# A change to a kernel

A Trainium2 kernel in raw Bass. Each change is traced through the code before it is run; then its result is given, and at the end why.

## The inputs

From the reference program:

~~~python
kernel_name = 'mk_dlrm_tower_d1_rec_r8_c8d6f2'
~~~

The reference program's inputs, by name, type and shape:

~~~text
r_gnn_feature: float32 [1024, 128]
ids: int32 [1024, 33]
tbl_0: float32 [1250, 128]
tbl_1: float32 [1000, 128]
tbl_2: float32 [125000, 128]
tbl_3: float32 [1250, 128]
tbl_4: float32 [1000, 128]
tbl_5: float32 [1250, 128]
tbl_6: float32 [1000, 128]
tbl_7: float32 [1000, 128]
tbl_8: float32 [12500, 128]
tbl_9: float32 [1000, 128]
tbl_10: float32 [1250, 128]
tbl_11: float32 [1000, 128]
tbl_12: float32 [1250, 128]
tbl_13: float32 [1250, 128]
tbl_14: float32 [1250, 128]
tbl_15: float32 [1000, 128]
tbl_16: float32 [1250, 128]
tbl_17: float32 [1250, 128]
tbl_18: float32 [12500, 128]
tbl_19: float32 [1000, 128]
tbl_20: float32 [1250, 128]
tbl_21: float32 [1000, 128]
tbl_22: float32 [1000, 128]
tbl_23: float32 [12500, 128]
tbl_24: float32 [1250, 128]
tbl_25: float32 [1250, 128]
tbl_26: float32 [12500, 128]
tbl_27: float32 [12500, 128]
tbl_28: float32 [1000, 128]
tbl_29: float32 [1000, 128]
tbl_30: float32 [1000, 128]
tbl_31: float32 [12500, 128]
tbl_32: float32 [12500, 128]
W_top1: float32 [384, 512]
b_top1: float32 [512]
W_top2: float32 [512, 256]
b_top2: float32 [256]
W_top3: float32 [256, 1]
L0_rec_attn_W: float32 [128, 128]
L0_rec_attn_b: float32 [128]
~~~

## The kernel

This version passes the check below. Lines that stand in the diff are not repeated here, as marked.

~~~python
import concourse.bass as bass
from concourse import mybir
from contextlib import ExitStack
BATCH, FIELDS, DIM, GNN = 1024, 33, 128, 128
VOCAB = [1250, 1000, 125000, 1250, 1000, 1250, 1000, 1000, 12500, 1000, 1250, 1000, 1250, 1250, 1250, 1000, 1250,
         1250, 12500, 1000, 1250, 1000, 1000, 12500, 1250, 1250, 12500, 12500, 1000, 1000, 1000, 12500, 12500]
HIDDEN1, HIDDEN2 = 512, 256
def dlrm_tower_kernel(nc, gnn_t, ids, tables, w_top1, b_top1, w_top2, b_top2, w_top3, attn_w_t, attn_b, out):
    fp32, fp32r, int32, uint32 = mybir.dt.float32, mybir.dt.float32r, mybir.dt.int32, mybir.dt.uint32
    ALU, ACT, AX = mybir.AluOpType, mybir.ActivationFunctionType, mybir.AxisListType
    P = 128
    TILES = BATCH // P
    SHIFTS = (FIELDS - 1) // 2
    PAIRS = SHIFTS * FIELDS
    HALF = PAIRS // 2
    WRAPPED = FIELDS + SHIFTS
    GROUPS, QUADS = 4, P // 4
    ITERS = QUADS // 2
    ROWS = 2 * GROUPS
    UNITS = ROWS // 2
    FINAL = 16
    FSTEPS = P // FINAL
    CHUNK = FINAL // 2
# ... lines 24 to 34 stand in the diff
        def sb(name, shape, dt=fp32):
            return ctx.enter_context(nc.sbuf_tensor(name, shape, dt))
        def sem(name):
# ... lines 38 to 46 stand in the diff
        zeros = sb("zeros", [P, GROUPS])
        weights = sb("weights", [P, FIELDS * (WRAPPED + 1)])
        weight_parts = sb("weight_parts", [P, FIELDS, PARTS], fp32r)
        weights_t = sb("weights_t", [P, EVEN, P], fp32r)
        field_parts = sb("field_parts", [P, 2, CHUNK, DIM], fp32r)
        weighted = sb("weighted", [P, FINAL, FIELDS])
# ... lines 53 to 58 stand in the diff
        w3 = sb("w3", [P, HIDDEN2 // P])
        b1 = sb("b1", [P, HIDDEN1 // P])
        b2 = sb("b2", [P, HIDDEN2 // P])
        neg_max = sb("neg_max", [P, 2])
# ... lines 63 to 69 stand in the diff
        index_loaded = sem("index_loaded")
        consts_loaded = sem("consts_loaded")
        tower_loaded = sem("tower_loaded")
        gathered = sem("gathered")
# ... lines 74 to 90 stand in the diff
        softmax_step = sem("softmax_step")
        parts_ready = sem("parts_ready")
        weights_filled = sem("weights_filled")
        weights_copied = sem("weights_copied")
        final_filled = sem("final_filled")
        final_multiplied = sem("final_multiplied")
        final_summed = sem("final_summed")
        ONE = 1
        fields_filled = sem("fields_filled")
        fields_copied = sem("fields_copied")
# ... lines 101 to 125 stand in the diff
                        for part, source in enumerate((raw_scratch, low_scratch, raw_scratch)):
                            src = source[bass.ds(P * T + FINAL * k + CHUNK * c, CHUNK), :, :]
                            dst = field_parts[part * FIELDS:(part + 1) * FIELDS, c, :, :].bitcast(fp32)
                            sp.dma_start(dst, src.rearrange("b j d -> j b d")).then_inc(parts_loaded[c], 16)
# ... lines 130 to 137 stand in the diff
                if has_prev:
                    load_parts(T - 1)
                if has_next:
                    store_rows(T + 1)
            load_index(0)
            sp.dma_start(attn_w[:, :], attn_w_t).then_inc(consts_loaded, 16)
            sp.dma_start(attn_bias[:, :], attn_b).then_inc(consts_loaded, 16)
            sp.dma_start(gnn[:, :], gnn_t).then_inc(consts_loaded, 16)
            sp.dma_start(w1[:, :, :], w_top1.rearrange("(k p) n -> p k n", p=P)).then_inc(tower_loaded, 16)
            sp.dma_start(w2[:, :, :], w_top2.rearrange("(k p) n -> p k n", p=P)).then_inc(tower_loaded, 16)
            sp.dma_start(w3[:, :], w_top3).then_inc(tower_loaded, 16)
            sp.dma_start(b1[:, :], b_top1).then_inc(tower_loaded, 16)
            sp.dma_start(b2[:, :], b_top2).then_inc(tower_loaded, 16)
            store_rows(0)
            tile(0, False, True)
# ... lines 153 to 160 stand in the diff
        def _(pool):
            def gather(T, f):
                if f == 0:
                    wait(pool, index_loaded, 16 * (T + 1))
                    if not (isinstance(T, int) and T == 0):
                        wait_apart(pool, (fields_filled, TGROUPS * T), (raw_stored, 16 * T),
                                   (low_made, LOW_PART_STEPS * T))
# ... lines 168 to 178 stand in the diff
                                      gnn[:, bass.ts(T, P)].rearrange("p (g t) -> p g t", g=GROUPS)
                                      [:, :, bass.ds(t, 1)].rearrange("p g o -> p (g o)")).then_inc(gnn_col_ready, 1)
# ... lines 181 to 193 stand in the diff
            nc.gpsimd.memset(zeros[:, :], 0.0)
            nc.gpsimd.memset(gnn_col[:, :, :, :], 0.0).then_inc(ident_zeroed, 1)
            pool.wait_ge(ident_zeroed, 2)
            nc.gpsimd.affine_select(out=ident[:, :], in_=ident[:, :], compare_op=ALU.not_equal, fill=1.0, base=0,
                                    pattern=[[-1, P]], channel_multiplier=1).then_inc(ident_made, 1)
            pool.wait_ge(consts_loaded, 48)
            tile(0, True)
            with pool.Fori(1, TILES - 1) as T:
                tile(T, True)
            tile(TILES - 1, False)
        @block.vector
        def _(dve):
            def wrap_fields(T):
                dve.wait_ge(fields_copied, TGROUPS * (T + 1))
                f = fields[:, bass.ds(T % 2, 1), :, :].rearrange("p o b f -> p (o b) f")
# ... lines 209 to 257 stand in the diff
                f = fields[:, bass.ds(T % 2, 1), bass.ds(FINAL * k, FINAL), 0:FIELDS].rearrange(
# ... lines 259 to 265 stand in the diff
                                        ALU.add).then_inc(final_summed, 1)
            def tile(T, has_prev, has_next):
# ... lines 268 to 311 stand in the diff
                act.wait_ge(neg_max_ready, T + 1)
                at = weights[:, :].rearrange("p (i w) -> p w i", w=WRAPPED + 1)[:, 1:1 + SHIFTS, :]
                nc.scalar.activation(at.rearrange("p (c k) i -> p c k i", c=2),
                                     scores_psum[:, :, 0:HALF].rearrange("p c (k i) -> p c k i", i=FIELDS),
                                     ACT.Exp, bias=neg_max[:, 1:2], accum_out=total[:, 0:1]).then_inc(exp_done, 1)
            def copy_weights(T, m):
                n = min(4, FIELDS - 4 * m)
                act.wait_ge(weights_filled, TGROUPS * T + m + 1)
                nc.scalar.activation(weights_t[0:PARTS, 4 * m:4 * m + n, :],
                                     side_psum[0:PARTS, m % 2, 0:n * P].rearrange("p (i b) -> p i b", b=P),
                                     ACT.Copy).then_inc(weights_copied, 1)
            def copy_fields(T, m):
                n = min(4, FIELDS - 4 * m)
                act.wait_ge(fields_filled, TGROUPS * T + m + 1)
# ... lines 326 to 417 stand in the diff
                    if not (isinstance(T, int) and T <= 1):
                        pe.wait_ge(final_multiplied, FSTEPS * (T - 1) + ONE)
                    else:
                        wait(pe, fields_copied, TGROUPS * T)
                elif m >= 2:
                    pe.wait_ge(fields_copied, TGROUPS * T + m - 1)
                for f in range(4 * m, min(4 * m + 4, FIELDS)):
                    last = nc.tensor.transpose(side_psum[:, m % 2, (f - 4 * m) * P:(f - 4 * m + 1) * P],
                                               rows[:, f, :], ident[:, :])
                last.then_inc(fields_filled, 1)
            def final(T, k):
                step = FSTEPS * T + k
                pe.wait_ge(weights_copied, TGROUPS * (T + 1))
                pe.wait_ge(final_multiplied, step + ONE)
                for c in range(2):
                    pe.wait_ge(parts_loaded[c], 48 * (step + 1))
                    for b in range(CHUNK):
                        at = weights_t[0:PARTS, :, bass.ds(FINAL * k + CHUNK * c + b, 1)].rearrange("p i o -> p (i o)")
# ... lines 436 to 512 stand in the diff
    from concourse.bass_utils import run_bass_kernel_spmd
    nc = bacc.Bacc("TRN2", target_bir_lowering=False, num_devices=1)
    arrays = {}
    def dram(name, array):
        array = np.ascontiguousarray(array)
        arrays[name] = array
        return nc.dram_tensor(name, array.shape, mybir.dt.from_np(array.dtype), kind="ExternalInput").ap()
    def columns(vector):
        return np.asarray(vector).reshape(-1, 128).T
    out = nc.dram_tensor("out", (BATCH, 1), mybir.dt.float32, kind="ExternalOutput").ap()
    dlrm_tower_kernel(
        nc,
        gnn_t=dram("gnn_t", np.asarray(inputs["r_gnn_feature"]).T),
        ids=dram("ids", inputs["ids"]),
        tables=[dram(f"tbl_{f}", inputs[f"tbl_{f}"]) for f in range(FIELDS)],
        w_top1=dram("w_top1", inputs["W_top1"]),
        b_top1=dram("b_top1", columns(inputs["b_top1"])),
        w_top2=dram("w_top2", inputs["W_top2"]),
        b_top2=dram("b_top2", columns(inputs["b_top2"])),
        w_top3=dram("w_top3", columns(inputs["W_top3"])),
        attn_w_t=dram("attn_w_t", np.asarray(inputs["L0_rec_attn_W"]).T),
        attn_b=dram("attn_b", np.asarray(inputs["L0_rec_attn_b"]).reshape(-1, 1)),
        out=out)
    got = run_bass_kernel_spmd(nc, [arrays], core_ids=[0])
    return got.results[0]["out"]
~~~

## The check

Each version is built for the chip and then run in the instruction-level simulator with its race detector on. The run must end, and the outputs must be finite and agree with the reference within bounds. A version can fail by a data race, a semaphore race, a deadlock, NaN or inf, wrong values, a read of memory that it has not written, or a refusal by the build. The simulator fills memory that was never written with NaN and refuses most reads of bytes that still belong to an earlier tile.

## Change 1, to the kernel above

~~~diff
--- before.py
+++ after.py
@@ -24,11 +24,13 @@
     EVEN = FIELDS + 1
     PARTS = 3 * FIELDS
     TGROUPS = (FIELDS + 3) // 4
-    LOW_PART_STEPS = 4
-    LOW_D = DIM // LOW_PART_STEPS
+    SPLIT = UNITS - 1
+    LOW_PART_STEPS = 3
+    LOW_FIELDS = FIELDS // LOW_PART_STEPS
+    STEP_SLOTS = 8
     U_WEIGHTS, U_FINAL, U_NEXT = 2, 3, 3 + FSTEPS
     GATHERS = FIELDS // U_NEXT
-    assert GATHERS * U_NEXT == FIELDS and U_NEXT + 1 + LOW_PART_STEPS == ITERS
+    assert GATHERS * U_NEXT == FIELDS and U_NEXT + 2 + LOW_PART_STEPS == ITERS
     low_scratch = nc.dram_tensor("low_scratch", (BATCH, FIELDS, DIM), fp32).ap()
     raw_scratch = nc.dram_tensor("raw_scratch", (BATCH, FIELDS, DIM), fp32).ap()
     with ExitStack() as ctx:
@@ -38,9 +40,11 @@
             return ctx.enter_context(nc.semaphore(name))
         index = sb("index", [P, FIELDS], int32)
         rows = sb("rows", [P, FIELDS, DIM])
-        low = sb("low", [P, FIELDS, DIM])
+        low = sb("low", [P, 2, LOW_FIELDS, DIM])
         fields = sb("fields", [P, 2, P, WRAPPED])
         inner = sb("inner", [P, UNITS, 2, PAIRS])
+        inner_high = sb("inner_high", [P, SPLIT, 2, PAIRS], fp32r)
+        inner_low = sb("inner_low", [P, SPLIT, 2, PAIRS], fp32r)
         fm = sb("fm", [P, 2, GROUPS, PAIRS])
         gnn = sb("gnn", [P, BATCH])
         gnn_col = sb("gnn_col", [P, 2, GROUPS, QUADS])
@@ -53,6 +57,8 @@
         attn_out = sb("attn_out", [P, BATCH])
         ident = sb("ident", [P, P])
         attn_w = sb("attn_w", [P, GNN])
+        attn_w_high = sb("attn_w_high", [P, GNN], fp32r)
+        attn_w_low = sb("attn_w_low", [P, GNN], fp32r)
         attn_bias = sb("attn_bias", [P, 1])
         w1 = sb("w1", [P, 3, HIDDEN1])
         w2 = sb("w2", [P, HIDDEN1 // P, HIDDEN2])
@@ -63,7 +69,7 @@
         total = sb("total", [P, 2])
         result = sb("result", [1, BATCH])
         h1 = fields[:, :, :, :].rearrange("p a b f -> p (a b f)")[:, 0:4 * BATCH].rearrange("p (m b) -> p m b", m=4)
-        h2 = low[:, :, :].rearrange("p f d -> p (f d)")[:, 0:2 * BATCH].rearrange("p (m b) -> p m b", m=2)
+        h2 = rows[:, :, :].rearrange("p f d -> p (f d)")[:, 0:2 * BATCH].rearrange("p (m b) -> p m b", m=2)
         main_psum = ctx.enter_context(nc.psum_tensor("main_psum", [P, 2, 2, 512], fp32))
         scores_psum = ctx.enter_context(nc.psum_tensor("scores_psum", [P, 2, 512], fp32))
         side_psum = ctx.enter_context(nc.psum_tensor("side_psum", [P, 2, 512], fp32))
@@ -74,17 +80,21 @@
         raw_stored = sem("raw_stored")
         low_stored = sem("low_stored")
         parts_loaded = [sem(f"parts_loaded{c}") for c in range(2)]
+        last_parts_loaded = [sem(f"last_parts_loaded{c}") for c in range(STEP_SLOTS)]
         stored = sem("stored")
         ident_zeroed = sem("ident_zeroed")
         ident_made = sem("ident_made")
         buffers_cleared = sem("buffers_cleared")
-        products_ready = sem("products_ready")
+        full_ready = sem("full_ready")
+        staged = sem("staged")
+        high_made = sem("high_made")
+        split_ready = sem("split_ready")
+        attn_w_split = sem("attn_w_split")
         main_done = sem("main_done")
         relu_done = sem("relu_done")
         gnn_col_cleared = sem("gnn_col_cleared")
         gnn_col_ready = sem("gnn_col_ready")
-        quad_scored = sem("quad_scored")
-        scores_ready = sem("scores_ready")
+        scored = sem("scored")
         max_ready = sem("max_ready")
         neg_max_ready = sem("neg_max_ready")
         exp_done = sem("exp_done")
@@ -101,25 +111,34 @@
         fields_wrapped = sem("fields_wrapped")
         low_masked = sem("low_masked")
         low_made = sem("low_made")
-        scaled = sem("scaled")
+        w1_summed = sem("w1_summed")
         layer_filled = sem("layer_filled")
         layer_copied = sem("layer_copied")
         waits_passed = sem("waits_passed")
         SOFTMAX_STEPS = 4
+        TOWER_COLUMNS = [slice(0, BATCH // 2), slice(BATCH // 2, BATCH - P), slice(BATCH - P, BATCH)]
+        TOWER_BANKS = (HIDDEN1 + HIDDEN2) // P + 1
+        step_banks = (side_psum, scores_psum)
+        def last_slot(slot):
+            if slot < 2:
+                return field_parts[:, slot, :, :]
+            buffer, at = ((inner_high, slot - 2) if slot < 5 else (inner_low, slot - 5))
+            flat = buffer[:, :, :, :].rearrange("p u r q -> p (u r q)")
+            return flat[:, CHUNK * DIM * at:CHUNK * DIM * (at + 1)].rearrange("p (b d) -> p b d", d=DIM)
         def wait(eng, semaphore, value):
             if not isinstance(value, int) or value > 0:
                 eng.wait_ge(semaphore, value)
         def wait_apart(eng, *waits):
             for semaphore, value in waits:
                 eng.wait_ge(semaphore, value)
-            eng.sem_inc(waits_passed, 1)
+                eng.sem_inc(waits_passed, 1)
         block = ctx.enter_context(nc.Block())
         @block.sync
         def _(sp):
             def load_index(T):
                 sp.dma_start(index[:, :], ids[bass.ts(T, P), :]).then_inc(index_loaded, 16)
             def load_parts(T):
-                wait_apart(sp, (raw_stored, 16 * (T + 1)), (low_stored, 16 * (T + 1)))
+                wait_apart(sp, (raw_stored, 16 * (T + 1)), (low_stored, 16 * LOW_PART_STEPS * (T + 1)))
                 with sp.Fori(0, FSTEPS) as k:
                     sp.wait_ge(final_filled, FSTEPS * T + k + ONE)
                     for c in range(2):
@@ -130,8 +149,11 @@
             def store_rows(T):
                 sp.wait_ge(gathered, 16 * FIELDS * (T + 1))
                 sp.dma_start(raw_scratch[bass.ts(T, P), :, :], rows[:, :, :]).then_inc(raw_stored, 16)
-                sp.wait_ge(low_made, LOW_PART_STEPS * (T + 1))
-                sp.dma_start(low_scratch[bass.ts(T, P), :, :], low[:, :, :]).then_inc(low_stored, 16)
+                for third in range(LOW_PART_STEPS):
+                    n = LOW_PART_STEPS * T + third
+                    wait_apart(sp, (low_made, n + 1))
+                    dst = low_scratch[bass.ts(T, P), LOW_FIELDS * third:LOW_FIELDS * (third + 1), :]
+                    sp.dma_start(dst, low[:, third % 2, :, :]).then_inc(low_stored, 16)
             def tile(T, has_prev, has_next):
                 if has_next:
                     load_index(T + 1)
@@ -153,8 +175,20 @@
             with sp.Fori(1, TILES - 1) as T:
                 tile(T, True, True)
             tile(TILES - 1, True, False)
-            load_parts(TILES - 1)
-            sp.wait_ge(layer_copied, 2 * 7)
+            T = TILES - 1
+            sp.wait_ge(raw_stored, 16 * TILES)
+            sp.wait_ge(low_stored, 16 * LOW_PART_STEPS * TILES)
+            sp.wait_ge(main_done, BATCH)
+            sp.wait_ge(final_filled, FSTEPS * T + ONE)
+            for chunk in range(2 * FSTEPS):
+                slot = chunk % STEP_SLOTS
+                if chunk >= STEP_SLOTS:
+                    sp.wait_ge(final_filled, FSTEPS * T + (chunk - STEP_SLOTS) // 2 + 1 + ONE)
+                for part, source in enumerate((raw_scratch, low_scratch, raw_scratch)):
+                    src = source[P * T + CHUNK * chunk:P * T + CHUNK * (chunk + 1), :, :]
+                    dst = last_slot(slot)[part * FIELDS:(part + 1) * FIELDS, :, :].bitcast(fp32)
+                    sp.dma_start(dst, src.rearrange("b j d -> j b d")).then_inc(last_parts_loaded[slot], 16)
+            sp.wait_ge(layer_copied, TOWER_BANKS * len(TOWER_COLUMNS))
             sp.dma_start(out.rearrange("b o -> o b"), result[:, :]).then_inc(stored, 16)
             sp.wait_ge(stored, 16)
         @block.gpsimd
@@ -168,11 +202,11 @@
                 nc.gpsimd.indirect_dma_start(
                     out=rows[:, f, :], out_offset=None, in_=tables[f],
                     in_offset=bass.IndirectOffsetOnAxis(ap=index[:, f:f + 1], axis=0)).then_inc(gathered, 16)
-            def set_column(T, t, s, first):
-                q = QUADS * T + t
+            def set_column(T, u, s, first=False):
+                t = 2 * u + s
                 before = QUADS - 2 + s if first else t - 2
-                if not isinstance(q, int) or q > 1:
-                    wait_apart(pool, (quad_scored, q - 1))
+                if not first or s == 0 and not (isinstance(T, int) and T == 0):
+                    wait_apart(pool, (scored, ITERS * T + (0 if first else u)))
                 nc.gpsimd.tensor_copy(gnn_col[:, s, :, bass.ds(before, 1)].rearrange("p g o -> p (g o)"),
                                       zeros[:, :]).then_inc(gnn_col_cleared, 1)
                 nc.gpsimd.tensor_copy(gnn_col[:, s, :, bass.ds(t, 1)].rearrange("p g o -> p (g o)"),
@@ -181,13 +215,13 @@
             def tile(T, has_next):
                 for u in range(U_NEXT):
                     for s in range(2):
-                        set_column(T, 2 * u + s, s, u == 0)
+                        set_column(T, u, s, u == 0)
                     if has_next:
                         for f in range(GATHERS * u, GATHERS * (u + 1)):
                             gather(T + 1, f)
                 with pool.Fori(U_NEXT, ITERS) as u:
                     for s in range(2):
-                        set_column(T, 2 * u + s, s, False)
+                        set_column(T, u, s)
             for f in range(FIELDS):
                 gather(0, f)
             nc.gpsimd.memset(ident[:, :], 0.0).then_inc(ident_zeroed, 1)
@@ -209,49 +243,77 @@
                 nc.vector.tensor_copy(f[:, :, FIELDS:WRAPPED], f[:, :, 0:SHIFTS]).then_inc(fields_wrapped, 1)
                 dve.wait_ge(fields_wrapped, T + 1)
             def product(T, u, n):
-                w = UNITS * ITERS * T + UNITS * u + n
                 t = 2 * u + n // 2
-                wait(dve, main_done, 2 * (w - UNITS + 1))
+                it = ITERS * T + u
+                if not (isinstance(it, int) and it == 0):
+                    if n == 0:
+                        dve.wait_ge(main_done, ROWS * (it - 1) + 2)
+                    else:
+                        dve.wait_ge(split_ready, SPLIT * (it - 1) + n)
                 start = (T % 2) * (P * WRAPPED) + (GROUPS // 2 * (n % 2) * QUADS + t) * WRAPPED
                 row = 2 * P * WRAPPED
                 left = bass.AP(fields, start, [[row, P], [QUADS * WRAPPED, 2], [0, SHIFTS], [1, FIELDS]])
                 right = bass.AP(fields, start + 1, [[row, P], [QUADS * WRAPPED, 2], [1, SHIFTS], [1, FIELDS]])
                 nc.vector.tensor_tensor(inner[:, n, :, :].rearrange("p r (k i) -> p r k i", k=SHIFTS), left, right,
-                                        ALU.mult).then_inc(products_ready, 1)
-            def iteration(T, u, step=None):
-                for n in range(UNITS):
-                    product(T, u, n)
-                    if n == 1 and step is not None:
-                        final(T - 1, step)
-            def make_low(T, quarter):
-                d = bass.ds(LOW_D * quarter, LOW_D)
-                n = LOW_PART_STEPS * T + quarter
-                nc.vector.tensor_scalar(low[:, :, d].bitcast(uint32), rows[:, :, d].bitcast(uint32), 0xFFFFF000,
-                                        None, ALU.bitwise_and).then_inc(low_masked, 1)
+                                        ALU.mult).then_inc(staged if n else full_ready, 1)
+            def remainder(T, u, n):
+                it = ITERS * T + u
+                dve.wait_ge(high_made, SPLIT * it + n)
+                nc.vector.tensor_tensor(inner_low[:, n - 1, :, :], inner[:, n, :, :],
+                                        inner_high[:, n - 1, :, :].bitcast(fp32), ALU.subtract).then_inc(split_ready, 1)
+            def iteration(T, u, between=()):
+                between = list(between) + [None] * 3
+                product(T, u, 0)
+                product(T, u, 1)
+                if between[0]:
+                    between[0]()
+                product(T, u, 2)
+                remainder(T, u, 1)
+                if between[1]:
+                    between[1]()
+                product(T, u, 3)
+                remainder(T, u, 2)
+                if between[2]:
+                    between[2]()
+                remainder(T, u, 3)
+            def make_low(T, third):
+                n = LOW_PART_STEPS * T + third
+                part = rows[:, LOW_FIELDS * third:LOW_FIELDS * (third + 1), :]
+                to = low[:, third % 2, :, :]
+                if third == 0:
+                    if not (isinstance(T, int) and T == 0):
+                        dve.wait_ge(low_stored, 16 * LOW_PART_STEPS * T)
+                elif third == 2:
+                    dve.wait_ge(low_stored, 16 * (n - 1))
+                nc.vector.tensor_scalar(to.bitcast(uint32), part.bitcast(uint32), 0xFFFFF000, None,
+                                        ALU.bitwise_and).then_inc(low_masked, 1)
                 dve.wait_ge(low_masked, n + 1)
-                nc.vector.tensor_tensor(low[:, :, d], rows[:, :, d], low[:, :, d], ALU.subtract).then_inc(low_made, 1)
-            def softmax(T):
-                square = weights[:, 0:FIELDS * WRAPPED].rearrange("p (i j) -> p i j", j=WRAPPED)
-                dve.wait_ge(scores_ready, T + 1)
+                nc.vector.tensor_tensor(to, part, to, ALU.subtract).then_inc(low_made, 1)
+            square = weights[:, 0:FIELDS * WRAPPED].rearrange("p (i j) -> p i j", j=WRAPPED)
+            def softmax_max(T):
+                dve.wait_ge(scored, ITERS * (T + 1))
                 nc.vector.tensor_reduce(neg_max[:, 0:1], scores_psum[:, :, 0:HALF], AX.XY, ALU.max).then_inc(max_ready, 1)
                 dve.wait_ge(max_ready, T + 1)
                 nc.vector.tensor_scalar(neg_max[:, 1:2], neg_max[:, 0:1], -1.0, None, ALU.mult).then_inc(neg_max_ready, 1)
+            def softmax_norm(T):
                 dve.wait_ge(exp_done, T + 1)
                 nc.vector.reciprocal(total[:, 1:2], total[:, 0:1]).then_inc(softmax_step, 1)
                 dve.wait_ge(softmax_step, SOFTMAX_STEPS * T + 1)
                 nc.vector.tensor_scalar(weights[:, 0:FIELDS * WRAPPED], weights[:, 0:FIELDS * WRAPPED], total[:, 1:2],
-                                        None, ALU.mult).then_inc(softmax_step, 1)
+                                        100.0, ALU.mult, ALU.mult).then_inc(softmax_step, 1)
                 dve.wait_ge(softmax_step, SOFTMAX_STEPS * T + 2)
                 nc.vector.tensor_copy(square[:, SHIFTS + 1:FIELDS, 0:SHIFTS],
                                       square[:, SHIFTS + 1:FIELDS, FIELDS:WRAPPED]).then_inc(softmax_step, 1)
+            def softmax_high(T):
                 dve.wait_ge(softmax_step, SOFTMAX_STEPS * T + 3)
                 nc.vector.tensor_copy(
                     weight_parts[:, :, 0:2 * FIELDS].rearrange("p i (c j) -> p i c j", c=2),
                     square[:, :, None, 0:FIELDS].to_broadcast([P, FIELDS, 2, FIELDS])).then_inc(softmax_step, 1)
+            def softmax_low(T):
                 dve.wait_ge(softmax_step, SOFTMAX_STEPS * T + 4)
                 nc.vector.tensor_tensor(weight_parts[:, :, 2 * FIELDS:PARTS], square[:, :, 0:FIELDS],
                                         weight_parts[:, :, 0:FIELDS].bitcast(fp32), ALU.subtract).then_inc(parts_ready, 1)
-            def final(T, k):
+            def final(T, k, banks=side_psum):
                 step = FSTEPS * T + k
                 dve.wait_ge(final_filled, step + 1 + ONE)
                 dve.wait_ge(final_summed, step + ONE)
@@ -259,7 +321,7 @@
                     "p o (c b) f -> p (o c) b f", c=2)
                 nc.vector.tensor_tensor(
                     weighted[:, :, :].rearrange("p (c b) f -> p c b f", c=2),
-                    side_psum[:, :, 0:CHUNK * EVEN].rearrange("p c (b f) -> p c b f", f=EVEN)[:, :, :, 0:FIELDS],
+                    banks[:, :, 0:CHUNK * EVEN].rearrange("p c (b f) -> p c b f", f=EVEN)[:, :, :, 0:FIELDS],
                     f, ALU.mult).then_inc(final_multiplied, 1)
                 dve.wait_ge(final_multiplied, step + 1 + ONE)
                 nc.vector.tensor_reduce(attn_out[:, bass.ds(P * T + FINAL * k, FINAL)], weighted[:, :, :], AX.X,
@@ -268,44 +330,54 @@
                 wrap_fields(T)
                 iteration(T, 0)
                 if has_prev:
-                    softmax(T - 1)
-                with dve.Fori(1, U_FINAL + 1) as u:
+                    softmax_max(T - 1)
+                    iteration(T, 1, (lambda: softmax_norm(T - 1), lambda: softmax_high(T - 1),
+                                     lambda: softmax_low(T - 1)))
+                else:
+                    iteration(T, 1)
+                with dve.Fori(2, U_FINAL + 1) as u:
                     iteration(T, u)
                 with dve.Fori(U_FINAL + 1, U_NEXT + 1) as u:
-                    iteration(T, u, u - (U_FINAL + 1) if has_prev else None)
+                    iteration(T, u, (lambda: final(T - 1, u - (U_FINAL + 1)),) if has_prev else ())
                 if has_prev:
                     wait_apart(dve, (weights_filled, TGROUPS * T))
                 if has_next:
-                    wait_apart(dve, (gathered, 16 * FIELDS * (T + 2)),
-                               (low_stored, 16 * (T + 1)))
-                with dve.Fori(U_NEXT + 1, ITERS) as u:
-                    iteration(T, u)
-                    if has_next:
-                        make_low(T + 1, u - (U_NEXT + 1))
+                    wait_apart(dve, (gathered, 16 * FIELDS * (T + 2)))
+                iteration(T, U_NEXT + 1)
+                for third in range(LOW_PART_STEPS):
+                    iteration(T, U_NEXT + 2 + third, (lambda: make_low(T + 1, third),) if has_next else ())
             dve.sem_inc(final_multiplied, ONE)
             dve.sem_inc(final_summed, ONE)
             nc.vector.memset(weights[:, :], 0.0)
             nc.vector.memset(weights_t[:, :, :].bitcast(fp32), 0.0).then_inc(buffers_cleared, 1)
+            dve.wait_ge(consts_loaded, 48)
+            nc.vector.tensor_copy(attn_w_high[:, :], attn_w[:, :]).then_inc(attn_w_split, 1)
+            dve.wait_ge(attn_w_split, 1)
+            nc.vector.tensor_tensor(attn_w_low[:, :], attn_w[:, :], attn_w_high[:, :].bitcast(fp32),
+                                    ALU.subtract).then_inc(attn_w_split, 1)
+            dve.wait_ge(tower_loaded, 80)
+            nc.vector.tensor_tensor(w1[:, 0, :], w1[:, 0, :], w1[:, 2, :], ALU.add).then_inc(w1_summed, 1)
             dve.wait_ge(gathered, 16 * FIELDS)
-            for quarter in range(LOW_PART_STEPS):
-                make_low(0, quarter)
+            for third in range(LOW_PART_STEPS):
+                make_low(0, third)
             tile(0, False, True)
             with dve.Fori(1, TILES - 1) as T:
                 tile(T, True, True)
             tile(TILES - 1, True, False)
-            softmax(TILES - 1)
-            with dve.Fori(0, FSTEPS) as k:
-                final(TILES - 1, k)
-            dve.wait_ge(final_summed, FSTEPS * TILES + ONE)
-            nc.vector.tensor_scalar(attn_out[:, :], attn_out[:, :], 100.0, None, ALU.mult).then_inc(scaled, 1)
+            softmax_max(TILES - 1)
+            softmax_norm(TILES - 1)
+            softmax_high(TILES - 1)
+            softmax_low(TILES - 1)
+            for k in range(FSTEPS):
+                final(TILES - 1, k, step_banks[k % 2])
         @block.scalar
         def _(act):
             def relu(T, u, b):
                 n = P * T + ROWS * u + b
                 s, g = b // GROUPS, b % GROUPS
                 act.wait_ge(main_done, n + 1)
-                if g == 0:
-                    wait(act, quad_scored, QUADS * T + 2 * u + s - 1)
+                if b == 0:
+                    wait(act, scored, ITERS * T + u)
                 nc.scalar.activation(fm[:, s, g, :].rearrange("p (c h) -> p c h", c=2), main_psum[:, b % 2, :, 0:HALF],
                                      ACT.Relu, bias=attn_bias[:, 0:1]).then_inc(relu_done, 1)
             def exponentials(T):
@@ -326,92 +398,117 @@
                 f = fields[:, bass.ds(T % 2, 1), :, 4 * m:4 * m + n].rearrange("p o b f -> p f (o b)")
                 nc.scalar.activation(f, side_psum[:, m % 2, 0:n * P].rearrange("p (f b) -> p f b", b=P),
                                      ACT.Copy).then_inc(fields_copied, 1)
-            def iteration(T, u, also=None, tile_of=None):
+            def high(T, u, n):
+                it = ITERS * T + u
+                act.wait_ge(staged, SPLIT * it + n)
+                if not (isinstance(it, int) and it == 0):
+                    act.wait_ge(main_done, ROWS * (it - 1) + 2 * (n + 1))
+                nc.scalar.activation(inner_high[:, n - 1, :, :], inner[:, n, :, :], ACT.Copy).then_inc(high_made, 1)
+            def iteration(T, u, also=None, last=False):
                 for b in range(ROWS):
+                    n = b // 2 + 3
+                    if b % 2 == 0 and n % UNITS != 0:
+                        if n < UNITS:
+                            high(T, u, n)
+                        elif not last:
+                            high(T, u + 1, n - UNITS)
                     relu(T, u, b)
                     if also:
-                        also(tile_of, b)
+                        also(b)
                 if also:
-                    also(tile_of, ROWS)
+                    also(ROWS)
             def tile(T, has_prev, has_next):
-                for b in range(ROWS):
-                    relu(T, 0, b)
-                    if b == GROUPS and has_prev:
+                def after_scores(b):
+                    if b == 2:
                         exponentials(T - 1)
+                iteration(T, 0, after_scores if has_prev else None)
                 iteration(T, 1)
-                iteration(T, U_WEIGHTS, copy_weights if has_prev else None, T - 1)
+                iteration(T, U_WEIGHTS, (lambda m: copy_weights(T - 1, m)) if has_prev else None)
                 with act.Fori(U_FINAL, U_NEXT) as u:
                     iteration(T, u)
                 if has_prev:
                     act.wait_ge(final_multiplied, FSTEPS * T + ONE)
-                if has_next:
-                    iteration(T, U_NEXT, copy_fields, T + 1)
-                else:
-                    iteration(T, U_NEXT)
-                with act.Fori(U_NEXT + 1, ITERS) as u:
+                iteration(T, U_NEXT, (lambda m: copy_fields(T + 1, m)) if has_next else None)
+                with act.Fori(U_NEXT + 1, ITERS - 1) as u:
                     iteration(T, u)
+                iteration(T, ITERS - 1, last=not has_next)
+            def tower(part, bank):
+                cols = TOWER_COLUMNS[part]
+                width = cols.stop - cols.start
+                jobs = [(h1[:, m, cols], b1[:, m:m + 1]) for m in range(HIDDEN1 // P)]
+                jobs += [(h2[:, m, cols], b2[:, m:m + 1]) for m in range(HIDDEN2 // P)]
+                for to, bias in jobs:
+                    act.wait_ge(layer_filled, bank + 1)
+                    nc.scalar.activation(to, main_psum[:, bank % 2, 0, 0:width], ACT.Relu,
+                                         bias=bias).then_inc(layer_copied, 1)
+                    bank += 1
+                act.wait_ge(layer_filled, bank + 1)
+                nc.scalar.activation(result[0:1, cols], main_psum[0:1, bank % 2, 0, 0:width],
+                                     ACT.Copy).then_inc(layer_copied, 1)
+                return bank + 1
             for m in range(TGROUPS):
                 copy_fields(0, m)
             act.wait_ge(consts_loaded, 48)
             act.wait_ge(buffers_cleared, 1)
+            high(0, 0, 1)
+            high(0, 0, 2)
             tile(0, False, True)
             with act.Fori(1, TILES - 1) as T:
                 tile(T, True, True)
             tile(TILES - 1, True, False)
             exponentials(TILES - 1)
+            act.wait_ge(tower_loaded, 80)
+            bank = tower(0, 0)
             for m in range(TGROUPS):
                 copy_weights(TILES - 1, m)
-            act.wait_ge(tower_loaded, 80)
-            n = 0
-            for half in range(2):
-                cols = slice(512 * half, 512 * half + 512)
-                for m in range(HIDDEN1 // P):
-                    act.wait_ge(layer_filled, n + 1)
-                    nc.scalar.activation(h1[:, m, cols], main_psum[:, n % 2, 0, :], ACT.Relu,
-                                         bias=b1[:, m:m + 1]).then_inc(layer_copied, 1)
-                    n += 1
-                for m in range(HIDDEN2 // P):
-                    act.wait_ge(layer_filled, n + 1)
-                    nc.scalar.activation(h2[:, m, cols], main_psum[:, n % 2, 0, :], ACT.Relu,
-                                         bias=b2[:, m:m + 1]).then_inc(layer_copied, 1)
-                    n += 1
-                act.wait_ge(layer_filled, n + 1)
-                nc.scalar.activation(result[0:1, cols], main_psum[0:1, n % 2, 0, :], ACT.Copy).then_inc(layer_copied, 1)
-                n += 1
+            bank = tower(1, bank)
+            tower(2, bank)
         @block.tensor
         def _(pe):
             def main(T, u, b):
                 n = P * T + ROWS * u + b
-                if b % 2 == 0:
-                    pe.wait_ge(products_ready, UNITS * ITERS * T + UNITS * u + b // 2 + 1)
+                unit, row = b // 2, b % 2
+                if row == 0:
+                    it = ITERS * T + u
+                    if unit == 0:
+                        pe.wait_ge(full_ready, it + 1)
+                    else:
+                        pe.wait_ge(split_ready, SPLIT * it + unit)
                 wait(pe, relu_done, n - 1)
                 for c in range(2):
-                    last = nc.tensor.matmul(main_psum[:, b % 2, c, 0:HALF], attn_w[:, :],
-                                            inner[:, b // 2, b % 2, c * HALF:(c + 1) * HALF], start=True, stop=True)
+                    half = slice(c * HALF, (c + 1) * HALF)
+                    if unit == 0:
+                        passes = [(attn_w, inner[:, 0, row, half])]
+                    else:
+                        high, low_ = inner_high[:, unit - 1, row, half], inner_low[:, unit - 1, row, half]
+                        passes = [(attn_w_high, high), (attn_w_low, high), (attn_w_high, low_)]
+                    for i, (w, x) in enumerate(passes):
+                        last = nc.tensor.matmul(main_psum[:, b % 2, c, 0:HALF], w[:, :], x, start=i == 0,
+                                                stop=i == len(passes) - 1)
                 last.then_inc(main_done, 1)
-            def score(T, t, s, start=False, stop=False):
-                q = QUADS * T + t
-                pe.wait_ge(relu_done, GROUPS * (q + 1))
-                pe.wait_ge(gnn_col_ready, q + 1)
+            def score(T, u, start=False, stop=False):
+                it = ITERS * T + u
+                pe.wait_ge(relu_done, ROWS * (it + 1))
+                pe.wait_ge(gnn_col_ready, 2 * (it + 1))
                 if start:
                     wait(pe, exp_done, T)
-                for c in range(2):
-                    for g in range(GROUPS):
-                        last = nc.tensor.matmul(scores_psum[QUADS * g:QUADS * (g + 1), c, 0:HALF], gnn_col[:, s, g, :],
-                                                fm[:, s, g, c * HALF:(c + 1) * HALF], start=start, stop=stop)
-                last.then_inc(quad_scored, 1)
+                for s in range(2):
+                    for c in range(2):
+                        for g in range(GROUPS):
+                            last = nc.tensor.matmul(
+                                scores_psum[QUADS * g:QUADS * (g + 1), c, 0:HALF], gnn_col[:, s, g, :],
+                                fm[:, s, g, c * HALF:(c + 1) * HALF], start=start and s == 0, stop=stop and s == 1)
+                last.then_inc(scored, 1)
             def transpose_weights(T, m):
                 if m == 0:
                     pe.wait_ge(parts_ready, T + 1)
-                    pe.wait_ge(fields_copied, TGROUPS * min_tile(T + 2))
+                    pe.wait_ge(fields_copied, TGROUPS * (TILES if isinstance(T, int) else T + 2))
                 elif m >= 2:
                     pe.wait_ge(weights_copied, TGROUPS * T + m - 1)
                 for i in range(4 * m, min(4 * m + 4, FIELDS)):
                     last = nc.tensor.transpose(side_psum[0:PARTS, m % 2, (i - 4 * m) * P:(i - 4 * m + 1) * P],
                                                weight_parts[:, i, :].bitcast(fp32), ident[:, :])
                 last.then_inc(weights_filled, 1)
-            def min_tile(T):
-                return min(T, TILES) if isinstance(T, int) else T
             def transpose_fields(T, m):
                 if m == 0:
                     pe.wait_ge(gathered, 16 * FIELDS * (T + 1))
@@ -436,77 +533,86 @@
                         last = nc.tensor.matmul(side_psum[:, c, EVEN * b:EVEN * (b + 1)],
                                                 field_parts[0:PARTS, c, b, :], at, start=True, stop=True)
                 last.then_inc(final_filled, 1)
-            def iteration(T, u, also=None, tile_of=None, step=None):
+            def last_final(k):
+                step = FSTEPS * (TILES - 1) + k
+                pe.wait_ge(final_multiplied, step - 1 + ONE)
+                for c in range(2):
+                    chunk = 2 * k + c
+                    pe.wait_ge(last_parts_loaded[chunk % STEP_SLOTS], 48 * (chunk // STEP_SLOTS + 1))
+                    for b in range(CHUNK):
+                        last = nc.tensor.matmul(step_banks[k % 2][:, c, EVEN * b:EVEN * (b + 1)],
+                                                last_slot(chunk % STEP_SLOTS)[0:PARTS, b, :],
+                                                weights_t[0:PARTS, :, CHUNK * chunk + b], start=True, stop=True)
+                last.then_inc(final_filled, 1)
+            def iteration(T, u, also=None, step=None):
                 for b in range(ROWS):
                     main(T, u, b)
-                    if b % GROUPS == 1:
-                        s = b // GROUPS
-                        score(T, 2 * u + s - 1, 1 - s)
+                    if b == 0:
+                        score(T, u - 1, start=isinstance(u, int) and u == 1)
                     if also:
-                        also(tile_of, b)
+                        also(b)
                     if b == GROUPS and step is not None:
                         final(T - 1, step)
                 if also:
-                    also(tile_of, ROWS)
+                    also(ROWS)
             def tile(T, has_prev, has_next):
                 for b in range(ROWS):
                     main(T, 0, b)
-                    if b == 1 and has_prev:
-                        last_quad(T - 1)
-                    if b == GROUPS + 1:
-                        score(T, 0, 0, start=True)
+                    if b == 0 and has_prev:
+                        score(T - 1, ITERS - 1, stop=True)
                 iteration(T, 1)
-                iteration(T, U_WEIGHTS, transpose_weights if has_prev else None, T - 1)
+                iteration(T, U_WEIGHTS, (lambda m: transpose_weights(T - 1, m)) if has_prev else None)
                 with pe.Fori(U_FINAL, U_NEXT) as u:
                     iteration(T, u, step=u - U_FINAL if has_prev else None)
-                iteration(T, U_NEXT, transpose_fields if has_next else None, T + 1)
+                iteration(T, U_NEXT, (lambda m: transpose_fields(T + 1, m)) if has_next else None)
                 with pe.Fori(U_NEXT + 1, ITERS) as u:
                     iteration(T, u)
-            def last_quad(T):
-                score(T, QUADS - 1, 1, stop=True)
-                pe.wait_ge(quad_scored, QUADS * (T + 1))
-                nc.tensor.nop().then_inc(scores_ready, 1)
             pe.sem_inc(final_filled, ONE)
             pe.wait_ge(ident_made, 1)
             for m in range(TGROUPS):
                 transpose_fields(0, m)
             pe.wait_ge(consts_loaded, 48)
+            pe.wait_ge(attn_w_split, 2)
             tile(0, False, True)
             with pe.Fori(1, TILES - 1) as T:
                 tile(T, True, True)
             tile(TILES - 1, True, False)
-            last_quad(TILES - 1)
+            score(TILES - 1, ITERS - 1, stop=True)
+            def tower(part, bank):
+                cols = TOWER_COLUMNS[part]
+                width = cols.stop - cols.start
+                layers = [[(w1[:, 0, m * P:(m + 1) * P], gnn[:, cols]), (w1[:, 1, m * P:(m + 1) * P], attn_out[:, cols])]
+                          for m in range(HIDDEN1 // P)]
+                layers += [[(w2[:, k, m * P:(m + 1) * P], h1[:, k, cols]) for k in range(HIDDEN1 // P)]
+                           for m in range(HIDDEN2 // P)]
+                layers += [[(w3[:, k:k + 1], h2[:, k, cols]) for k in range(HIDDEN2 // P)]]
+                for job, terms in enumerate(layers):
+                    if job in (HIDDEN1 // P, HIDDEN1 // P + HIDDEN2 // P):
+                        pe.wait_ge(layer_copied, bank)
+                    else:
+                        wait(pe, layer_copied, bank - 1)
+                    outputs = 1 if job == len(layers) - 1 else P
+                    for i, (w, x) in enumerate(terms):
+                        last = nc.tensor.matmul(main_psum[0:outputs, bank % 2, 0, 0:width], w, x, start=i == 0,
+                                                stop=i == len(terms) - 1)
+                    last.then_inc(layer_filled, 1)
+                    bank += 1
+                return bank
+            pe.wait_ge(tower_loaded, 80)
+            pe.wait_ge(w1_summed, 1)
+            pe.wait_ge(relu_done, BATCH)
+            pe.wait_ge(final_summed, FSTEPS * (TILES - 1) + ONE)
+            bank = tower(0, 0)
             for m in range(TGROUPS):
                 transpose_weights(TILES - 1, m)
-            with pe.Fori(0, FSTEPS) as k:
-                final(TILES - 1, k)
-            pe.wait_ge(tower_loaded, 80)
-            pe.wait_ge(scaled, 1)
-            n = 0
-            features = (gnn, attn_out, gnn)
-            for half in range(2):
-                cols = slice(512 * half, 512 * half + 512)
-                for m in range(HIDDEN1 // P):
-                    wait(pe, layer_copied, n - 1)
-                    for k, feature in enumerate(features):
-                        last = nc.tensor.matmul(main_psum[:, n % 2, 0, :], w1[:, k, m * P:(m + 1) * P],
-                                                feature[:, cols], start=k == 0, stop=k == 2)
-                    last.then_inc(layer_filled, 1)
-                    n += 1
-                pe.wait_ge(layer_copied, n)
-                for m in range(HIDDEN2 // P):
-                    wait(pe, layer_copied, n - 1)
-                    for k in range(HIDDEN1 // P):
-                        last = nc.tensor.matmul(main_psum[:, n % 2, 0, :], w2[:, k, m * P:(m + 1) * P],
-                                                h1[:, k, cols], start=k == 0, stop=k == HIDDEN1 // P - 1)
-                    last.then_inc(layer_filled, 1)
-                    n += 1
-                pe.wait_ge(layer_copied, n)
-                for k in range(HIDDEN2 // P):
-                    last = nc.tensor.matmul(main_psum[0:1, n % 2, 0, :], w3[:, k:k + 1], h2[:, k, cols],
-                                            start=k == 0, stop=k == HIDDEN2 // P - 1)
-                last.then_inc(layer_filled, 1)
-                n += 1
+            pe.wait_ge(weights_copied, TGROUPS * TILES)
+            for k in range(FSTEPS // 2):
+                last_final(k)
+            bank = tower(1, bank)
+            for k in range(FSTEPS // 2, FSTEPS):
+                last_final(k)
+            pe.wait_ge(final_summed, FSTEPS * TILES + ONE)
+            tower(2, bank)
 def kernel(**inputs):
     import numpy as np
     import concourse.bacc as bacc
~~~

### Trace

1. Hunks in order.
- Constants: SPLIT=3, LOW_PART_STEPS=3, LOW_FIELDS=11, STEP_SLOTS=8; the assert becomes U_NEXT+2+3==ITERS.
- Buffers: `low` becomes [P,2,11,128]; `inner_high`, `inner_low` [P,3,2,528] fp32r and `attn_w_high/low` are new; `h2` moves onto `rows`.
- Semaphores: `full_ready`, `staged`, `high_made`, `split_ready`, `scored`, `last_parts_loaded[8]`, `w1_summed`. `wait_apart` increments once per wait.
- SP: low stored in thirds; last tile's parts loaded through eight slots.
- Pool: `set_column` waits on `scored`.
- DVE: split products, softmax in four pieces, w1 sum, factor 100 in the weights.
- ACT: `high` copies and `tower`. PE: three passes per split unit, `score` per iteration, tower in three column parts.

2. Constants. FSTEPS=8, so U_NEXT=11, ITERS=16, 11+2+3=16. GATHERS=3. UNITS=4, SPLIT=3, PAIRS=16*33=528, HALF=264. The assert holds.

3. Space per partition. `fields` 2*128*49*4=50176; `rows` 16896; `low` 11264 (was 16896); `inner` 4*2*528*4=16896; high and low 3*2*528*4=12672 each; `fm` 2*4*528*4=16896; `gnn` 4096; `gnn_col` 1024; `weights` 33*50*4=6600; `weight_parts` 33*99*4=13068; `weights_t` 34*128*4=17408; `field_parts` 2*8*128*4=8192; `weighted` 16*33*4=2112; `attn_out` 4096; `ident` 512; three attn_w tensors 1536; `w1` 6144; `w2` 4096; `index` 132; `result` 4096. Running: 50176+16896+11264+16896=95232; +25344=120576; +16896=137472; +4096+1024+6600=149192; +13068+17408+8192=187860; +2112+4096+512+1536=196116; +6144+4096+132+4096=210584; plus zeros, w3, b1, b2, small ones: 16+8+16+8+8+8+4=68, giving 210652. The usable limit is about 208 KiB = 212992. Remaining margin is about 2,200 bytes. Padding per tensor to 32 bytes adds at most about 30 tensors*31=930. It fits.

4. Aliases. `h2` needs 2*1024=2048 of rows' 4224 elements. `last_slot`: flat inner_high is 3*2*528=3168 elements; three slots of 1024 give 3072. Slots 2..4 take inner_high, 5..7 inner_low. `h1` needs 4096 of the fields buffer; flattened, element 0 starts at buffer 0, which spans 6272 elements. Tile 7 uses buffer 1, so final(7) reads are untouched by h1. Buffer 0's last reader is final(6), a DVE instruction counted by `final_summed`; the first h1 write follows `layer_filled`, which PE raises after `final_summed >= 57`, steps 0..55. That closes buffer 0. Rows for h2: readers are transposes, make_low(7), raw store of tile 7. The h2 write comes after split units of tile 7 and low_made long past; transitively, DVE's final(6,7) chain... is SP's raw store of tile 7 ordered before ACT's h2 write? See step 9.

5. DVE products. `product(T,u,0)` waits main_done ROWS*(it-1)+2, rows 0 and 1 of the previous iteration: correct for inner[:,0]. For n≥1 the wait is split_ready 3(it-1)+n, so the remainder n that read inner[:,n] is done. ACT's high read of inner[:,n] precedes that remainder by `high_made`. `remainder(n)` writes inner_low[n-1], last read by PE in the previous iteration rows 2n,2n+1. No own main_done wait appears, but `high` waits main_done ROWS*(it-1)+2(n+1), and remainder waits on high_made; transitive, closed. PE reads split_ready SPLIT*it+unit, covering high and low.

6. Does the pipeline deadlock? ACT order in an iteration: b=0 has n=3: high(u,3) then relu 0; b=2 n=4, skipped; b=4 n=5 gives high(u+1,1); b=6 n=6 gives high(u+1,2). high(u+1,1) waits staged 3(it+1)+1 and main_done 8it+4. At b=4 relu 0..3 are done, so rows 0..3 are consumable; main rows 0..3 need split_ready unit 1. DVE: product(u+1,0) waits main_done 8it+2, comes after remainder(u,3), which needs high(u,3), issued before relu(u,0). Fine. But the first iteration: high(0,0,1), (0,0,2) before the tile, staged 1,2: product 1, product 2, remainder 1, product 3, remainder 2, remainder 3. high 3 waits staged 3: product 3 follows remainder 1, which needs high_made 1. Good. main_done for later iterations: high(u,3) waits 8(it-1)+8, all previous rows; PE's last rows need relu_done n-1, issued earlier. Good. Across tiles: high(T,ITERS-1→ u+1=16,1) has it=16(T+1); staged from the next tile's wrap and product. DVE's next tile `wrap_fields` waits fields_copied 9(T+1), done at U_NEXT. Fine.

7. DVE waits between. iteration(T,1): softmax_norm(T-1) waits exp_done T, ACT exponentials after relu b=2 of iteration 0. exponentials waits neg_max_ready T, from softmax_max after iteration(T,0) on DVE, which needs remainder(0,3) → high(0,3), issued at b=0 before. softmax_max waits scored 16T, PE score(T-1,15) after main(T,0,0), needing relu_done 8*16T, ACT has them. DVE needs nothing of later ACT before: remainder(0,1..3) use high issued earlier. PE: main(T,0,b) b=4 waits relu 3, blocked until exponentials; fine. PE `score(T,0,start)` in iteration 1 waits exp_done T. Good. `total`, `neg_max` reuse is ordered by the softmax chain.

Weights WAR: exponentials(T) writes `weights` read by softmax_low(T-1) in iteration(T-1+1,1), long before; ACT waits neg_max_ready, after it on DVE in queue; the increment on max follows completion of low? DVE engine FIFO start with completion in order: max waits its own semaphores; parts_ready was waited by PE, whose weights_filled ACT waited on. Closed.

8. Scores. PE matmul score(T,u) uses columns 2u,2u+1 of gnn_col[s]; s=0 and s=1 both accumulate, start only at s==0 of u=1's call (u-1=0) and 4 groups in separate quadrants of one bank: each start clears only its quadrant. In c banks separate. `start=isinstance(u,int) and u==1`: iteration(T,1) is called with u=1 int. Good. Pool: set_column(u) waits scored 16T+u when not first, i.e. score(u-1) done before overwriting. For u=0, s=0, T>0 waits scored 16T. It clears column `t-2`. In first, before=30+s. Score waits gnn_col_ready 2(it+1). gnn_col_cleared precedes gnn_col_ready on Pool without a wait, but both copies cover the same partitions per core and complete on the same engine; does PE's wait order the clear? No wait line for `gnn_col_cleared` is printed there: the clear's `.then_inc(gnn_col_cleared, 1)` is followed directly by `nc.gpsimd.tensor_copy(...ts)`. Any wait would be in lines 181-193, unprinted partly; the second hunk shows line 181 as `def tile`. Lines 179-180 are the printed tail of that copy. So PE waits only gnn_col_ready, with clear completing earlier on an in-order engine; the arrangement is unchanged. ACT: relu waits scored 16T+u at b==0: fm[s,g] was read by score(u-1); at iteration u b=0 PE must have run score(u-1), which PE issues after main(u,0). main(u,0) needs relu n-1 and full_ready it+1. No cycle.

9. Relu waits on `scored` but main_psum: main(u,1) follows score(u-1) on PE. Fine. Now the end. PE: score(7,15) waits relu_done 1024; tower(0,0) waits final_summed 57. ACT tile 7 then exponentials(7), which waits neg_max_ready 8 from softmax_max(7) on scored 128; closed. SP raw_stored of tile 7 waited by SP before loading parts; ACT's h2 write in tower(0): is the rows read by the raw store ordered before? store_rows(7) runs in SP's tile(6). In SP tile(6): load_index, then load_parts(5), store_rows(7). ACT must have a path. DVE in tile(7) final(6,k) waits final_filled, whose PE waits parts_loaded, whose SP load_parts(6) waits raw_stored 16*7 and low_stored; SP executes it in tile(7) after store_rows(7), but is raw_stored for tile 7 waited on by then? load_parts(6): `wait_apart(sp, (raw_stored, 16*7), ...)`. Only 112, not 128; the store of tile 7 issued before that may be in flight. low_made for tile 7 is no wait on the store's completion. Other waits: Pool's gather waits raw_stored 16T for T+1 tiles; none for 128. SP itself waits raw_stored 128 after its tile(7), then issues last_parts loads; PE last_final waits them, but after tower(0). A later correction is not needed: the store of 7 has no printed completion wait upstream of ACT's h2 write. Gather is not called for tile 8. The Trainium skill says DMA completion is not FIFO per issuing engine, so the later `parts_loaded` DMAs on SP do not prove the raw store finished reading `rows`. This is an open hazard at the end of the run: a possible data race.

10. Low thirds. Startup: `make_low(0,0)` writes slot 0, low_made=1; SP issues store 0 (+16). `make_low(0,1)` writes slot 1, low_made=2; SP's `wait_apart(sp, (low_made, n + 1))` passes and store 1 (+16) is issued. Nothing in `store_rows` waits for store 0. Then DVE: `elif third == 2: dve.wait_ge(low_stored, 16 * (n - 1))`, with n=2, value 16. Is store 1 ordered after store 0 or after that wait? Store 1 depends on low_made 2, raised before the DVE wait. Both stores may be in flight on one semaphore, each adding 16 single steps as its engines finish. Value 16 can be met by a mixture, or by store 1 alone.

11. Effect. The skill's DMA page names this: two DMAs in flight sharing one semaphore let a partial-count wait pass early, and the advice is one semaphore per in-flight slot. After the wait the `tensor_scalar` overwrites slot 0, which store 0 may still read. The middle trip T=3 has n=11, wait 160, with stores 9 and 10 both in flight: same pattern. third==0 waits the full total 48T, so it is sound; SP's waits on 48(T+1) are totals too. The kernel elsewhere splits semaphores per slot (`parts_loaded[c]`, `last_parts_loaded[slot]`), and does not here.

12. Remaining places. `last_parts_loaded`: slot reuse waits final_filled of the step that read it, 56+(chunk-8)//2+2: correct. Slots in inner_high/low are loaded after main_done 1024, all reads done; field_parts slots after final_filled 57. `step_banks`: scores_psum first written by last_final(1) after weights_copied 72, past exponentials. last_final(k) waits final_multiplied 56+k, meaning step k-2 multiplied: bank free. transpose_weights(7) into side_psum after final_summed 57. ACT copies weights after tower(0), matching PE's order; tower 0 filled banks are 7, TOWER_BANKS=7, total 21. w1 fold: features 0 and 2 are both gnn, and w1_summed is waited. attn_out columns: part 0 covers 0..511, tiles 0..3; part 1 tiles 4..6, summed at 57; part 2 waits 65. Factor 100 is linear through the weights: values stay the same. The main passes' fp32r operands are written as fp32r by copies or subtraction, and products high*high+low*high+high*low keep near fp32 precision.

13. Ranking. The `low_stored` wait at 16*(3T+1) is met first, at startup, by increments of two unordered DMAs. The `rows`/`h2` overlap without a wait on raw_stored 128 comes only at the end. The `low_stored` ambiguity would vanish if DMAs of one queue counted as completing in order, which the DMA page denies. The forecast is a semaphore race on `low_stored`.

Verdict before the run: it fails with a semaphore race (chance of passing: 36 in 100).

### Result

The version failed with a semaphore race.

~~~text
SemaphoreRace: DVE (I-1204) waits for semaphore $105 low_stored >= 16, which can be met by SP (I-65) (incremented it to 16) and also by SP (I-68) (incremented it to 32): on hardware the wait may pass after either.
~~~

## Trying a fix

Steps 10 and 11 found this fault: the DVE wait `low_stored >= 16` can be met by SP I-65 (to 16) or I-68 (to 32). Repair needs completion counts per `low` slot. Step 8's successor, step 9, names another missing order, `rows` against `h2`; it is mended too.

~~~diff
--- before.py
+++ after.py
@@ -79,5 +79,5 @@
         gathered = sem("gathered")
         raw_stored = sem("raw_stored")
-        low_stored = sem("low_stored")
+        low_stored = [sem(f"low_stored{c}") for c in range(2)]
         parts_loaded = [sem(f"parts_loaded{c}") for c in range(2)]
         last_parts_loaded = [sem(f"last_parts_loaded{c}") for c in range(STEP_SLOTS)]
@@ -139,5 +139,6 @@
                 sp.dma_start(index[:, :], ids[bass.ts(T, P), :]).then_inc(index_loaded, 16)
             def load_parts(T):
-                wait_apart(sp, (raw_stored, 16 * (T + 1)), (low_stored, 16 * LOW_PART_STEPS * (T + 1)))
+                wait_apart(sp, (raw_stored, 16 * (T + 1)), (low_stored[0], 32 * (T + 1)),
+                           (low_stored[1], 16 * (T + 1)))
                 with sp.Fori(0, FSTEPS) as k:
                     sp.wait_ge(final_filled, FSTEPS * T + k + ONE)
@@ -154,5 +155,5 @@
                     wait_apart(sp, (low_made, n + 1))
                     dst = low_scratch[bass.ts(T, P), LOW_FIELDS * third:LOW_FIELDS * (third + 1), :]
-                    sp.dma_start(dst, low[:, third % 2, :, :]).then_inc(low_stored, 16)
+                    sp.dma_start(dst, low[:, third % 2, :, :]).then_inc(low_stored[third % 2], 16)
             def tile(T, has_prev, has_next):
                 if has_next:
@@ -178,5 +179,6 @@
             T = TILES - 1
             sp.wait_ge(raw_stored, 16 * TILES)
-            sp.wait_ge(low_stored, 16 * LOW_PART_STEPS * TILES)
+            sp.wait_ge(low_stored[0], 32 * TILES)
+            sp.wait_ge(low_stored[1], 16 * TILES)
             sp.wait_ge(main_done, BATCH)
             sp.wait_ge(final_filled, FSTEPS * T + ONE)
@@ -281,9 +283,8 @@
                 part = rows[:, LOW_FIELDS * third:LOW_FIELDS * (third + 1), :]
                 to = low[:, third % 2, :, :]
-                if third == 0:
-                    if not (isinstance(T, int) and T == 0):
-                        dve.wait_ge(low_stored, 16 * LOW_PART_STEPS * T)
-                elif third == 2:
-                    dve.wait_ge(low_stored, 16 * (n - 1))
+                if third == 2:
+                    dve.wait_ge(low_stored[0], 32 * T + 16)
+                elif not (isinstance(T, int) and T == 0):
+                    dve.wait_ge(low_stored[third], 16 * (2 - third) * T)
                 nc.vector.tensor_scalar(to.bitcast(uint32), part.bitcast(uint32), 0xFFFFF000, None,
                                         ALU.bitwise_and).then_inc(low_masked, 1)
@@ -459,4 +460,5 @@
             exponentials(TILES - 1)
             act.wait_ge(tower_loaded, 80)
+            act.wait_ge(raw_stored, 16 * TILES)
             bank = tower(0, 0)
             for m in range(TGROUPS):
~~~

Slot 0 takes two stores per tile and slot 1 one, giving totals 32 and 16 per tile. Each next store on a slot follows `low_made`, hence the DVE wait counting the earlier ones, so none is met early. The ACT wait for 128 orders the last raw store before `h2`, and that store depends on nothing in the tower. One more semaphore is used and no space. The main risk is a further race that the first message hid. Chance of passing: 70 in 100.

The patched version passed the check.

The run confirms the repair of `low_stored` in the simulator; it was not run on a chip. The per-slot counts cure the fault and keep both slots. "Repair needs completion counts per `low` slot" is too strict: on one semaphore, issuing each low store only after the count of all earlier ones would also do. The ACT wait is more order than needed, and no run tested it alone. "another missing order" is false: `make_low(7, 2)` waits for tile 7's first low store, issued on SP's queue behind the raw store.

## Why change 1 failed

The rule is in the Trainium skill's DMA page: a wait on one semaphore shared by two DMAs in flight can pass before the intended one has landed. The earlier kernel was protected because it made one low store per tile, and the next tile's stores followed a wait for the full count.

A chip is exposed too (not run): `tensor_scalar` could overwrite slot 0 while store 0 still reads it, corrupting `low_scratch`.

The trace in hindsight. The forecast was right. Steps 10 and 11 decided it: 16 at T=0 and 160 at T=3 recount correctly.

Step 10 is too wide in "or by store 1 alone". Both stores span 128 partitions on one queue, and on each engine store 1's increment lands after store 0's. A mixture can still reach 16 while one engine has not finished store 0.

Step 11 is false in "SP's waits on 48(T+1) are totals too". When `load_parts(T)` runs, `store_rows(T + 1)` is already issued, so up to 48(T+2) may be due. The wait is sound because `make_low(T + 1, 0)` first waits 48(T+1).

Step 6 is off by one tile in "DVE's next tile `wrap_fields` waits fields_copied 9(T+1)": with T the current tile, as in its it=16(T+1), the next tile waits for 9(T+2). Those copies are the ones made at `U_NEXT` of tile T, so its conclusion stands.

Step 7 is false in "b=4 waits relu 3, blocked until exponentials": row 4's `relu_done` wait needs only the relus of rows 0 to 2, and `exponentials` runs after relu 2. Row 5 is the first row held, and no cycle follows.

Step 8 is false in "Any wait would be in lines 181-193, unprinted partly": `set_column` is printed whole, and has no wait on `gnn_col_cleared`.

The `rows`/`h2` doubt in step 9 overlooked a path. The low store that `make_low(7, 2)` waits for is issued after the raw store and, like it, spans 128 partitions. Within one ring a later packet's write comes after an earlier packet's read, so that store's full count, which only the patched wait ensures, shows that the raw store has finished reading. This wait precedes `final_summed` 57 (not run on a chip). The patched version adds an ACT wait on `raw_stored` there, so its pass does not show whether the simulator accepts the path alone.

To carry over. When one DMA per tile is split into several that share a semaphore, check every wait below the total issued so far: unless the later DMA's issue is itself ordered after that wait, or after the increments that it counts, add such an order or give each buffer slot its own semaphore.
